# A change to a kernel

A Trainium2 kernel in raw Bass. Each change is traced through the code before it is run; then its result is given, and at the end why.

## The inputs

From the reference program:

~~~python
kernel_name = 'mk_xattn_seq_d2_seqx_r8_78e5ef'
~~~

The reference program's inputs, by name, type and shape:

~~~text
x: float32 [8, 256, 256]
ctx_2048: float32 [8, 1601, 256]
mask_Bx1xSxS2_ff0: float32 [8, 1, 256, 1601]
L0_xattn_Wq: float32 [256, 256]
L0_xattn_bq: float32 [256]
L0_xattn_Wk: float32 [256, 64]
L0_xattn_bk: float32 [64]
L0_xattn_Wv: float32 [256, 64]
L0_xattn_bv: float32 [64]
L0_xattn_Wo: float32 [256, 256]
L0_xattn_bo: float32 [256]
L0_xattn_gamma: float32 [256]
L0_xattn_beta: float32 [256]
L1_xattn_ln1_w: float32 [256]
L1_xattn_ln1_b: float32 [256]
L1_xattn_ln2_w: float32 [256]
L1_xattn_ln2_b: float32 [256]
L1_xattn_maa_x: float32 [256]
L1_xattn_maa_w1: float32 [256, 160]
L1_xattn_maa_w2: float32 [5, 32, 256]
L1_xattn_maa_stack: float32 [1, 5, 256]
L1_xattn_time_decay: float32 [256]
L1_xattn_td_w1: float32 [256, 64]
L1_xattn_td_w2: float32 [64, 256]
L1_xattn_u: float32 [32, 8, 1]
L1_xattn_Wr: float32 [256, 256]
L1_xattn_Wk: float32 [256, 256]
L1_xattn_Wv: float32 [256, 256]
L1_xattn_Wg: float32 [256, 256]
L1_xattn_Wo: float32 [256, 256]
L1_xattn_gn_w: float32 [256]
L1_xattn_gn_b: float32 [256]
L1_xattn_ffn_maa_k: float32 [256]
L1_xattn_ffn_maa_r: float32 [256]
L1_xattn_Wfk: float32 [256, 256]
L1_xattn_Wfr: float32 [256, 256]
L1_xattn_Wfv: float32 [256, 256]
~~~

## The kernel

This version passes the check below. Parts that the changes do not touch are left out, as marked.

~~~python
from contextlib import ExitStack
from math import prod
import concourse.bass as bass
from concourse import mybir
F32, BF16, I32 = mybir.dt.float32, mybir.dt.bfloat16, mybir.dt.int32
ACT, ALU, AX = mybir.ActivationFunctionType, mybir.AluOpType, mybir.AxisListType
P = 128
B, L, S, E = 8, 256, 1601, 256
NH, KV, HD = 32, 8, 8
G = NH // KV
EC, LC = E // P, L // P
NC = -(-S // P)
# ... lines 13 to 31 left out
T = TB * L
TC = T // P
# ... lines 34 to 47 stand in the diff
        self.sem, self.per = ctx.enter_context(nc.semaphore(name)), per
    def at(self, turn, k=None):
        return turn * self.per + (self.per if k is None else k)
# ... lines 51 to 65 left out
def build(nc, dram, out):
    ctx = ExitStack()
    with ctx:
        def sb(name, shape, dt=F32):
            return ctx.enter_context(nc.sbuf_tensor(name, shape, dt))
        def sig(name, per=1):
            return Signal(ctx, nc, name, per)
        k_st_d = nc.dram_tensor("k_stacked", [B, KV, NR, HD, S], BF16).ap()
        q_st_d = nc.dram_tensor("q_stacked", [B, NH, NR, HD, L], BF16).ap()
# ... lines 75 to 92 left out
        td1 = sb("td1", [P, EC, 64])
        td2 = sb("td2", [64, E])
        wsq = {n: sb("w_" + n, [P, EC, E]) for n in SQUARE_WEIGHTS}
        first_rows = sb("first_rows", [P, EC, B, 2])
        s_init = sb("s_init", [P, EC, B, HD])
# ... lines 98 to 100 left out
        x_t = sb("x_t", [P, EC, L])
# ... lines 102 to 130 left out
        xn = sb("xn", [P, LC, E])
# ... lines 132 to 136 left out
        mix = sb("mix", [P, EC, L])
# ... lines 138 to 140 left out
        xm = [sb(f"xm{n}", [P, EC, L]) for n in range(5)]
        td_h = sb("td_h", [64, L])
        k_c, r_c, g_c = (sb(n, [P, EC, L]) for n in ("k_c", "r_c", "g_c"))
        v_c = sb("v_c", [P, EC, L + 1])
        w_c = sb("w_c", [P, EC, L + 1])
        w_log = sb("w_log", [P, EC, L])
        vs = sb("vs", [P, HD, EC, L + 1])
# ... lines 148 to 151 left out
        g_tanh = mix
        rk, bonus = tmp[0], tmp[1]
        o_c, d_c, d_sq, std_o, og = xm
        xk2, xr2, kk_relu, kk_c = k_c, r_c, tmp[0], xm[0]
        rr_tanh, ff = as_rows(xm[1]), as_rows(xm[2])
        raw_v, raw_g = xm[0], xm[1]
# ... lines 158 to 160 left out
        def bank(n):
            return psum[:, n, :]
        def halves(n):
            return psum[:, n, :].rearrange("p (c l) -> p c l", c=2)
# ... lines 165 to 191 left out
        xn_ready, xt_turned, xa_ready, mix_ready = sig("xn_ready"), sig("xt_turned"), sig("xa_ready"), sig("mix_ready")
        h_done, h_ready = sig("h_done", 2), sig("h_ready", 2)
        xxx_done, xxx_used, xm_ready = sig("xxx_done", 5), sig("xxx_used", 5), sig("xm_ready", 5)
        td1_done, td1_ready, td2_done, w_log_ready, w_ready = (
            sig(n) for n in ("td1_done", "td1_ready", "td2_done", "w_log_ready", "w_ready"))
        k_done, v_done, r_done, g_done = (sig(n, 2) for n in ("k_done", "v_done", "r_done", "g_done"))
        k_ready, v_ready, r_ready, gt_ready, g_ready = (
            sig(n) for n in ("k_ready", "v_ready", "r_ready", "gt_ready", "g_ready"))
# ... lines 200 to 205 stand in the diff
        x1_done, x1_ready, xn2_ready = sig("x1_done", 2), sig("x1_ready"), sig("xn2_ready")
        xt2_turned, xa2_ready, xk2_ready, xr2_ready = (
# ... lines 208 to 215 left out
        def vec(name, c):
            n = CHANNEL_VECTORS.index(name)
            return chan[:, n, c:c + 1]
        def elements(it, lo):
            return [n if lo <= n < lo + B else None for n in (it + 2, it + 1, it, it - 1, it - 2)]
        def late_loads():
# ... lines 222 to 232 left out
            yield td1[:, :, :], c["L1_xattn_td_w1"].rearrange("(c p) n -> p c n", p=P)
            yield td2[:, :], c["L1_xattn_td_w2"]
            for n in ["Wr", "Wk", "Wfk", "Wfr", "Wfv"]:
                yield wsq[n][:, :, :], c[n + "_t"].rearrange("(c p) n -> p c n", p=P)
# ... lines 237 to 241 left out
            for j in range(HD):
                p0 = 32 * (j % 4) + 16 * (j // 4)
                yield wsq["Wo"][p0:p0 + 16, :, :], wo_rows[j]
                yield gn[p0:p0 + 16, :, :], gn_rows[j][:, at_gn:at_gn + 2, :]
            yield first_rows[:, :, :, :], c["first_rows"]
            yield s_init[:, :, :, :], c["s_init"]
# ... lines 248 to 251 left out
        def _(sp):
# ... lines 253 to 258 left out
            def load_mask(a):
                sp.wait_ge(kv_proj.sem, kv_proj.at(a))
                sp.dma_start(ctx_t[:, :, :], dram["mask"][a % B].rearrange("(c p) s -> p c s", p=P))\
                  .then_inc(mask_in.sem, 16)
            def store_k_parts(a):
                sp.wait_ge(k_low.sem, k_low.at(a))
                for r, n in enumerate(K_PARTS):
                    sp.dma_start(k_st_d[a % B][:, r], k_parts[:, n, :]).then_inc(k_out.sem, 16)
# ... lines 267 to 271 left out
            def load_stacks(n, g):
# ... lines 273 to 277 left out
                for half in range(2):
                    k0, p0 = 4 * g + 2 * half, HALF * half
                    sp.dma_start(k_stack[g][p0:p0 + DOT, :, :],
                                 k_st_d[n % B][k0:k0 + 2].rearrange("k r d s -> (r d) k s")).then_inc(stack_in[g].sem, 16)
# ... lines 282 to 291 stand in the diff
                    p0 = HALF * half + DOT
                    sp.dma_start(q_stack[g][p0:p0 + 3, :, :, :].rearrange("p t (u h) l -> p (t u) (h l)", u=2), src[half])\
                      .then_inc(shift_in[g].sem, 16)
# ... lines 295 to 298 left out
            def spread_v(c):
                sp.wait_ge(v_ready.sem, v_ready.at(c))
                if c > 0:
                    sp.wait_ge(gathered.sem, gathered.at(c - 1))
                for j in range(HD):
                    p0 = 32 * (j % 4) + 16 * (j // 4)
                    src = v_c[p0:p0 + 16, :, :].rearrange("p e l -> p (e l)").rearrange("p (a n) -> p a n", a=1)
                    sp.dma_start(vs[:, j, :, :].rearrange("p e l -> p (e l)"), src.broadcast_to([16, HD, EC * (L + 1)]))\
                      .then_inc(spread_in[j].sem, 16)
# ... lines 308 to 325 left out
            def all_turns(lo, general):
# ... lines 327 to 329 left out
                if not general:
                    load_mask(lo)
                    sp.wait_ge(cleared.sem, 1)
                store_k_parts(lo)
                store_q_parts(lo)
# ... lines 335 to 341 stand in the diff
                sp.wait_ge(q_proj.sem, q_proj.at(lo))
                load_ctx(lo + 1)
                load_x_t(lo + 1)
                for it in range(lo, hi + 2):
                    f, a, b, c, d = elements(it, lo)
                    for step in range(STEPS):
                        if general and b is not None:
                            chunk_masks(b, step)
                        if step == 0:
                            if b is not None:
                                load_stacks(b, 1)
# ... lines 353 to 388 stand in the diff
            sp.dma_start(chan[:, :, :], dram["chan"]).then_inc(early_in.sem, 16)
            sp.dma_start(ident[:, :], dram["ident"]).then_inc(early_in.sem, 16)
# ... lines 391 to 403 left out
        def _(pool):
# ... lines 405 to 418 left out
            def split_k(a):
                pool.wait_ge(kv_biased.sem, kv_biased.at(a))
                pool.wait_ge(k_out.sem, k_out.at(a - 1))
                nc.gpsimd.tensor_copy(k_parts[:, 0, :], kv32[0:64, :]).then_inc(k_high.sem, 1)
                pool.wait_ge(k_high.sem, k_high.at(a))
                nc.gpsimd.tensor_tensor(k_rest[:, :], kv32[0:64, :], k_parts[:, 0, :], ALU.subtract).then_inc(k_r1.sem, 1)
                pool.wait_ge(k_r1.sem, k_r1.at(a))
                nc.gpsimd.tensor_copy(k_parts[:, 1, :], k_rest[:, :]).then_inc(k_mid.sem, 1)
                pool.wait_ge(k_mid.sem, k_mid.at(a))
                nc.gpsimd.tensor_tensor(k_parts[:, 2, :], k_rest[:, :], k_parts[:, 1, :], ALU.subtract).then_inc(k_low.sem, 1)
# ... lines 429 to 451 left out
                  .then_inc(xb_ready.sem, 1)
            def mixed(c, n):
# ... lines 454 to 478 stand in the diff
            def prepare():
                pool.wait_ge(late_in.sem, ALL_LATE)
# ... lines 481 to 485 left out
                nc.gpsimd.tensor_scalar(block[:, :, :], block[:, :, :], 1.0 / HD, None, ALU.mult)
                for name, raw in (("Wv", raw_v), ("Wg", raw_g)):
                    for e in range(EC):
                        for m in range(EC):
                            last = nc.gpsimd.tensor_copy(
                                wsq[name][:, e, P * m:P * m + P].rearrange("p (j h) -> p j h", h=32)
# ... lines 492 to 494 left out
            def all_turns(lo):
# ... lines 496 to 498 left out
                for it in range(lo, hi + 2):
                    f, a, b, c, d = elements(it, lo)
# ... lines 501 to 504 left out
                            pool.wait_ge(weighed.sem, weighed.at(b - 1))
                        copy_v(b, 1)
# ... lines 507 to 515 stand in the diff
                        for n in range(5):
                            mixed(c, n)
                    if c is not None:
                        read_out(c)
                    if a is not None:
# ... lines 521 to 528 stand in the diff
            nc.gpsimd.memset(eps[:, 0:1], EPS0)
            nc.gpsimd.memset(eps[:, 1:2], EPS1)
# ... lines 531 to 545 left out
        def _(act):
            def project(a):
                act.wait_ge(early_in.sem, early_in.at(0))
                for n, (at, w) in enumerate(PIECE):
                    act.wait_ge(kv_proj.sem, kv_proj.at(a, n + 1))
                    nc.scalar.activation(kv32[:, at:at + w], bank(KV_FIRST[n])[:, 0:w], ACT.Identity, bias=b_kv[:, 0:1])\
# ... lines 552 to 560 left out
            def exp_tile(b, step, t):
# ... lines 562 to 566 left out
                nc.scalar.activation(probs[turn_step % NP][t][0:w, :, :], ps[t][0:w, :, :], ACT.Exp).then_inc(exped.sem, 1)
            def side(step, c, d):
                if d is not None:
                    if step == 6:
                        act.wait_ge(kk_done.sem, kk_done.at(d))
                        nc.scalar.activation(kk_relu[:, :, :], halves(6), ACT.Relu).then_inc(kk_relued.sem, 1)
                        act.wait_ge(kk_relued.sem, kk_relued.at(d))
                        nc.scalar.activation(kk_c[:, :, :], kk_relu[:, :, :], ACT.Square).then_inc(kk_ready.sem, 1)
                    if step == 10:
                        act.wait_ge(rr_done.sem, rr_done.at(d))
                        nc.scalar.activation(rr_tanh, halves(7), ACT.Tanh, scale=0.5).then_inc(rr_ready.sem, 1)
                if c is None:
                    return
                if step == 16:
                    act.wait_ge(h_done.sem, h_done.at(c))
                    nc.scalar.activation(h_a[:, :], bank(5)[:, 0:L], ACT.Tanh).then_inc(h_ready.sem, 1)
# ... lines 583 to 593 stand in the diff
                    nc.scalar.activation(w_c[:, :, 1:L + 1], w_log[:, :, :], ACT.Exp, scale=-1.0).then_inc(w_ready.sem, 1)
                if step == 30:
                    act.wait_ge(g_done.sem, g_done.at(c))
                    nc.scalar.activation(g_tanh[:, :, :], halves(7), ACT.Tanh, scale=0.5).then_inc(gt_ready.sem, 1)
# ... lines 598 to 600 left out
                if step == 42:
                    act.wait_ge(o_var.sem, o_var.at(c))
                    nc.scalar.activation(std_o[:, :, :], halves(5), ACT.Sqrt, bias=eps[:, 1:2]).then_inc(std_ready.sem, 1)
            def all_turns(lo):
                project(lo)
                for it in range(lo, lo + B + 2):
                    f, a, b, c, d = elements(it, lo)
# ... lines 608 to 620 left out
        def _(pe):
            def mm(dst, lhsT, rhs, start=True, stop=True):
                return nc.tensor.matmul(dst, lhsT, rhs, start=start, stop=stop)
            def project_kv(a, n, to):
                at, w = PIECE[n]
                pe.wait_ge(ctx_in[n].sem, ctx_in[n].at(a))
                for e in range(EC):
                    last = mm(bank(to)[:, 0:w], w_kv[:, e, :], ctx_t[:, e, at:at + w], e == 0, e == EC - 1)
                last.then_inc(kv_proj.sem, 1)
            def project_q(a, to):
                pe.wait_ge(xt_in.sem, xt_in.at(a))
                for m in range(EC):
                    for e in range(EC):
                        last = mm(halves(to)[:, m, :], w_q[:, e, P * m:P * m + P], x_t[:, e, :], e == 0, e == EC - 1)
                    last.then_inc(q_proj.sem, 1)
            def turn_v(a, part, to):
                pe.wait_ge(kv_biased.sem, kv_biased.at(a))
                chunks = range(8) if part == 0 else range(8, NC)
                for c in chunks:
                    w = WIDTH[c]
                    last = nc.tensor.transpose(bank(to)[0:w, 64 * (c % 8):64 * (c % 8) + 64], kv32[64:128, P * c:P * c + w],
# ... lines 642 to 667 left out
            def turn_shift(n, g):
                pe.wait_ge(shift_neg[g].sem, shift_neg[g].at(n))
                mm(bank(6)[0:32, 0:P], neg_shift[:, :], ident[:, :]).then_inc(shift_turned[g].sem, 1)
# ... lines 671 to 705 left out
            def turn_rows(x, to, done):
                for e in range(EC):
                    for lc in range(LC):
                        last = nc.tensor.transpose(halves(to)[:, e, P * lc:P * lc + P], x[:, lc, P * e:P * e + P],
                                                   ident[:, :])
                last.then_inc(done.sem, 1)
            def product(weight, x, to, done):
                for m in range(EC):
                    for e in range(EC):
                        last = mm(halves(to)[:, m, :], weight[:, e, P * m:P * m + P], x[:, e, :], e == 0, e == EC - 1)
                last.then_inc(done.sem, 2)
            def product_rows(x, weight, to, done):
                for lc in range(LC):
                    for e in range(EC):
                        last = mm(halves(to)[:, lc, :], x[:, e, P * lc:P * lc + P], weight[:, e, :], e == 0, e == EC - 1)
                last.then_inc(done.sem, 2)
            def mixes(c, pairs):
                for m in range(EC):
                    for f, to in pairs:
                        last = mm(halves(to)[:, m, :], w2[32 * f:32 * f + 32, P * m:P * m + P], h_a[32 * f:32 * f + 32, :])
                last.then_inc(xxx_done.sem, len(pairs))
            def gather(c, part):
                for j in range(4 * part, 4 * part + 4):
                    pe.wait_ge(y_ready.sem, y_ready.at(c, j + 1))
                    p0 = 32 * (j % 4)
                    last = mm(bank(5)[p0:p0 + 32, :], (heads_up if part else heads)[:, :], vs[:, j, :, 0:L],
                              part == 0, part == 1)
                last.then_inc(gathered.sem, 1)
            def score_rows(step, it, lo, general):
                f, a, b, c, d = elements(it, lo)
                if a is not None:
                    if step == (9 if it == lo else 3):
                        if it == lo:
# ... lines 739 to 743 left out
                        turn_v(a, 0, 5 if it == lo else 7)
                    elif step == (11 if it == lo else 7):
# ... lines 746 to 748 left out
                    elif step in A_ROUNDS:
                        r = A_ROUNDS.index(step)
# ... lines 751 to 760 left out
                if b is not None and step in B_ROUNDS:
# ... lines 762 to 770 left out
                        sub_round(b, 1, r)
                    elif r == 3:
# ... lines 773 to 781 stand in the diff
                if d is not None and step == 0:
                    pe.wait_ge(xn2_ready.sem, xn2_ready.at(d))
                    if a is not None:
                        pe.wait_ge(q_scaled.sem, q_scaled.at(a))
                    turn_rows(xn, 7, xt2_turned)
                if c is not None:
# ... lines 788 to 791 left out
                    elif step == 4:
# ... lines 793 to 795 left out
                            pe.wait_ge(prepared.sem, 1)
                        turn_rows(attn, 5, attn_turned)
# ... lines 798 to 806 stand in the diff
                            mm(halves(5)[:, 0, :], w1[:, e, 0:P], mix[:, e, :], e == 0, e == EC - 1)
                        for e in range(EC):
# ... lines 809 to 843 stand in the diff
                        pe.wait_ge(xxx_used.sem, xxx_used.at(c, 5))
                        product(wsq["Wg"], xm[4], 7, g_done)
                    elif step == 30:
                        pe.wait_ge(rk_ready.sem, rk_ready.at(c))
                        mm(bank(6), same[:, :, :], rk[:, :, :]).then_inc(rk_summed.sem, 1)
                    elif step == 36:
# ... lines 850 to 853 left out
                        else:
                            pe.wait_ge(k_ready.sem, k_ready.at(c))
                        gather(c, 0)
                        gather(c, 1)
                    elif step == 38:
# ... lines 859 to 863 left out
                        mm(bank(7), block[:, :, :], o_c[:, :, :]).then_inc(o_mean.sem, 1)
                    elif step == 40:
                        pe.wait_ge(d_squared.sem, d_squared.at(c))
                        mm(bank(5), block[:, :, :], d_sq[:, :, :]).then_inc(o_var.sem, 1)
                    elif step == 46:
# ... lines 869 to 875 left out
                        product_rows(og, wsq["Wo"], 6, x1_done)
                if d is not None:
                    if step == 4:
                        pe.wait_ge(xk2_ready.sem, xk2_ready.at(d))
                        pe.wait_ge(x1_ready.sem, x1_ready.at(d))
                        product(wsq["Wfk"], xk2, 6, kk_done)
                    elif step == 8:
# ... lines 883 to 885 left out
                        product_rows(xr2, wsq["Wfr"], 7, rr_done)
                    elif step == 10:
                        pe.wait_ge(kk_ready.sem, kk_ready.at(d))
# ... lines 889 to 900 stand in the diff
                    elif step == 30:
                        if c is not None:
                            pe.wait_ge(k_ready.sem, k_ready.at(c))
# ... lines 904 to 912 left out
                if c is not None and step == 16:
                    pe.wait_ge(h_ready.sem, h_ready.at(c))
                    if b is not None:
# ... lines 916 to 922 stand in the diff
                            if n == 0:
                                pe.wait_ge(v_kept.sem, v_kept.at(b))
# ... lines 925 to 929 left out
                    elif it == lo and step == 6:
# ... lines 931 to 933 left out
                if f is not None:
                    for n in range(NK):
# ... lines 936 to 947 left out
                        project_kv(f, n, KV_BANK[n])
# ... lines 949 to 968 left out
            def all_turns(lo, general):
                first_projection(lo, general)
                for it in range(lo, lo + B + 2):
                    f, a, b, c, d = elements(it, lo)
                    for step in range(0, STEPS, 2):
# ... lines 974 to 976 left out
                        score_rows(step - 1, it, lo, general)
# ... lines 978 to 987 left out
                            score_tile(b, step + 1, 1, general)
                        score_rows(step, it, lo, general)
                        side(step, it, lo, general)
                        if b is not None and step in DIVIDED:
                            weigh(b, step - 1)
                        if it == B and step == 10 and not general:
                            pe.wait_ge(over_counted.sem, 1)
                            mm(psum[0:1, 4, 0:1], over[:, 2:3], ones[:, :]).then_inc(over_summed.sem, 1)
            pe.wait_ge(early_in.sem, early_in.at(0))
            pe.wait_ge(cleared.sem, 1)
            pe.wait_ge(v_ones.sem, 1)
            zeros = vs[:, 0:2, :, :].rearrange("p j e l -> p (j e l)")
            mm(po, zeros[:, 0:P], zeros[:, P:P + 512]).then_inc(acc_cleared.sem, 1)
# ... lines 1001 to 1007 left out
        def _(dve):
# ... lines 1009 to 1013 left out
            def scale_q(a, at):
# ... lines 1015 to 1017 left out
                for m in range(EC):
                    last = nc.vector.tensor_scalar(q32[:, m, :], halves(at)[:, m, :], vec("bq", m), SCALE, ALU.add, ALU.mult)
                last.then_inc(q_scaled.sem, 1)
            def bias_kv(f, n, at_bank):
                at, w = PIECE[n]
                dve.wait_ge(kv_proj.sem, kv_proj.at(f, n + 1))
                if n == 0:
                    dve.wait_ge(v_turned.sem, v_turned.at(f - 1))
                    dve.wait_ge(k_low.sem, k_low.at(f - 1))
                nc.vector.tensor_scalar(kv32[:, at:at + w], bank(at_bank)[:, 0:w], b_kv[:, 0:1], None, ALU.add)\
                  .then_inc(kv_biased.sem, 1)
            def keep_v(a, part, at):
                dve.wait_ge(v_turned.sem, v_turned.at(a, part + 1))
                if a > 0:
                    dve.wait_ge(v_copied[1].sem, v_copied[1].at(a - 1))
                v = bank(at).rearrange("p (c d) -> p c d", d=KV * HD)
                if part == 0:
# ... lines 1035 to 1039 left out
            def see_mask(a, lc):
                dve.wait_ge(mask_in.sem, mask_in.at(a))
                nc.vector.tensor_reduce(mask_max[:, a, lc:lc + 1], ctx_t[:, lc, :], AX.X, ALU.max,
                                        apply_absolute_value=True).then_inc(mask_seen.sem, 1)
# ... lines 1044 to 1057 left out
            def reduce_step(n, g, r, general):
                if not general:
                    reduce_round(n, g, r)
                elif r == 3:
                    reduce_full(n, g)
# ... lines 1063 to 1088 left out
            def norm_output(b, group, at):
                g, pair = group // 2, group % 2
                dve.wait_ge(o_turned.sem, o_turned.at(b, group + 1))
                t = bank(at).rearrange("p (h c j d) -> p h c j d", h=2, c=LC, d=32)
                den = r_den[:, b % B, group, :]
                link(nc.vector.reciprocal(den.rearrange("p (u j) -> p u j", j=4),
                                          bank(at).rearrange("p (u j d) -> p u j d", j=4, d=32)[:, :, :, HD]))
                if group == 0 and b > 0:
                    dve.wait_ge(attn_turned.sem, attn_turned.at(b - 1))
                for hd in range(2):
                    for lc in range(LC):
                        u = LC * hd + lc
                        last = nc.vector.tensor_tensor(
                            attn[:, lc, P * g:P * g + P].rearrange("p (j h d) -> p j h d", h=G, d=HD)[:, :, 2 * pair + hd, :],
                            t[:, hd, lc, :, 0:HD],
                            den[:, 4 * u:4 * u + 4].rearrange("p (j d) -> p j d", d=1).broadcast_to([P, 4, HD]), ALU.mult)
# ... lines 1105 to 1114 left out
            def scaled_rows(dst, x, c, n):
                dve.wait_ge(rstd_ready.sem, rstd_ready.at(c, n + 1))
                for t in range(LC):
                    last = nc.vector.tensor_scalar(dst[:, t, :], x[:, t, :], moments[:, t, 0:1], rstd[:, t:t + 1],
                                                   ALU.subtract, ALU.mult)
                return last
            def token_differences(n, which, at, w, bias):
                for e in range(EC):
                    last = nc.vector.tensor_scalar(xa[:, e, 1:L + 1], halves(at)[:, e, :], vec(w, e), vec(bias, e),
                                                   ALU.mult, ALU.add)
                last.then_inc((xa_ready if which else xa2_ready).sem, 1)
                link(nc.vector.tensor_copy(xa[:, :, 0], first_rows[:, :, n % B, which]))
                dve.wait_ge((xa_ready if which else xa2_ready).sem, (xa_ready if which else xa2_ready).at(n))
                link(nc.vector.tensor_tensor(sx[:, :, :], xa[:, :, 0:L], xa[:, :, 1:L + 1], ALU.subtract))
            def shift_mix(dst, name, done):
                for e in range(EC):
                    last = nc.vector.scalar_tensor_tensor(dst[:, e, :], sx[:, e, :], vec(name, e), xa[:, e, 1:L + 1],
                                                          ALU.mult, ALU.add)
                last.then_inc(done.sem, 1)
            def mix_of(c, n):
                f = MIX_ORDER[n]
                at = (5, 7, 5, 7, 7)[n]
                dve.wait_ge(xxx_done.sem, xxx_done.at(c, (2, 2, 4, 4, 5)[n]))
                if n >= 2:
                    dve.wait_ge(xm_ready.sem, xm_ready.at(c, n - 1))
                for e in range(EC):
                    last = nc.vector.scalar_tensor_tensor(tmp[n % 2][:, e, :], halves(at)[:, e, :], vec(f"s{f}", e),
# ... lines 1142 to 1150 stand in the diff
            def count_over():
                low = xn[:, :, :].rearrange("p c n -> p (c n)")
# ... lines 1153 to 1160 left out
            def second_half(d):
                dve.wait_ge(xt2_turned.sem, xt2_turned.at(d))
                token_differences(d, 0, 7, "ln2_w", "ln2_b")
                shift_mix(xk2, "ffn_maa_k", xk2_ready)
            def write_out(d):
                dve.wait_ge(rr_ready.sem, rr_ready.at(d))
                dve.wait_ge(ff_done.sem, ff_done.at(d))
                nc.vector.scalar_tensor_tensor(ff, rr_tanh, 1.0, halves(6), ALU.add, ALU.mult).then_inc(ff_used.sem, 1)
# ... lines 1169 to 1171 left out
                nc.vector.scalar_tensor_tensor(y_out[:, :, :], ff, 0.5, x1[:, :, :], ALU.mult, ALU.add)\
                  .then_inc(out_ready.sem, 1)
            def all_turns(lo, general):
# ... lines 1175 to 1186 left out
                if not general:
                    see_mask(lo, 0)
                    see_mask(lo, 1)
                for r in range(4):
                    reduce_step(lo, 0, r, general)
                negate_shift(lo, 0)
                split_shift(lo, 0)
                for it in range(lo, lo + B + 2):
                    f, a, b, c, d = elements(it, lo)
                    if d is not None:
                        scaled_rows(xn, x1, d, 2).then_inc(xn2_ready.sem, 1)
                    if it == lo and a is not None:
                        for n in range(NK):
                            bias_kv(a, n, KV_SECOND[n])
# ... lines 1201 to 1203 left out
                        if not general:
                            see_mask(a, 0)
                            see_mask(a, 1)
                    if c is not None:
                        keep_output(c, 3)
                    if d is not None:
                        dve.wait_ge(xt2_turned.sem, xt2_turned.at(d))
                        token_differences(d, 0, 7, "ln2_w", "ln2_b")
                        shift_mix(xk2, "ffn_maa_k", xk2_ready)
                        shift_mix(xr2, "ffn_maa_r", xr2_ready)
                    if c is not None:
                        norm_output(c, 3, 5)
                    if it > lo and a is not None:
                        keep_v(a, 0, 7)
                    if c is not None:
                        dve.wait_ge(attn_turned.sem, attn_turned.at(c))
                        nc.vector.tensor_copy(attn_t[:, :, :], halves(5)).then_inc(attn_kept.sem, 1)
                        dve.wait_ge(xb_ready.sem, xb_ready.at(c))
                        dve.wait_ge(wo_done.sem, wo_done.at(c))
                        nc.vector.tensor_tensor(x0[:, :, :], halves(5), x_rows[:, :, :], ALU.add).then_inc(x0_ready.sem, 1)
                        dve.wait_ge(x0_ready.sem, x0_ready.at(c))
                        row_moments(x0, c, 0)
                    if it > lo and a is not None:
                        keep_v(a, 1, 6)
                    if c is not None:
                        link(scaled_rows(x0, x0, c, 0))
# ... lines 1230 to 1291 stand in the diff
                        nc.vector.scalar_tensor_tensor(g_c[:, :, :], g_tanh[:, :, :], 1.0, halves(7), ALU.add, ALU.mult)\
                          .then_inc(g_ready.sem, 1)
                        state_pass(c, 5)
                    if b is not None:
                        norm_output(b, 1, 5)
                    if c is not None:
                        dve.wait_ge(v_ready.sem, v_ready.at(c))
                        dve.wait_ge(rk_summed.sem, rk_summed.at(c))
                        nc.vector.tensor_tensor(bonus[:, :, :], halves(6), v_c[:, :, 1:L + 1], ALU.mult)\
                          .then_inc(bonus_ready.sem, 1)
# ... lines 1302 to 1319 stand in the diff
                        dve.wait_ge(gathered.sem, gathered.at(c))
                        dve.wait_ge(bonus_ready.sem, bonus_ready.at(c))
                        nc.vector.tensor_tensor(o_c[:, :, :], halves(5), bonus[:, :, :], ALU.add).then_inc(o_ready.sem, 1)
                        dve.wait_ge(o_ready.sem, o_ready.at(c))
                        dve.wait_ge(o_mean.sem, o_mean.at(c))
                        nc.vector.tensor_tensor(d_c[:, :, :], o_c[:, :, :], halves(7), ALU.subtract).then_inc(d_ready.sem, 1)
                    if b is not None:
                        keep_output(b, 2)
                    if f is not None:
                        bias_kv(f, 2, KV_BANK[2])
                        bias_kv(f, 3, KV_BANK[3])
                    if c is not None:
# ... lines 1332 to 1334 left out
                        link(nc.vector.tensor_tensor(o_c[:, :, :], d_c[:, :, :], std_o[:, :, :], ALU.mult))
                        for e in range(EC):
                            last = nc.vector.tensor_scalar(d_c[:, e, :], o_c[:, e, :], gn[:, 0, e:e + 1], gn[:, 1, e:e + 1],
                                                           ALU.mult, ALU.add)
                        link(last)
                        nc.vector.scalar_tensor_tensor(og[:, :, :], d_c[:, :, :], 0.5, g_c[:, :, :], ALU.mult, ALU.mult)\
# ... lines 1341 to 1343 left out
                    if c is not None:
                        dve.wait_ge(x1_done.sem, x1_done.at(c))
                        nc.vector.tensor_tensor(x1[:, :, :], halves(6), x0[:, :, :], ALU.add).then_inc(x1_ready.sem, 1)
# ... lines 1347 to 1356 left out
            nc.vector.memset(vs[:, 0:2, :, :], 0.0).then_inc(cleared.sem, 1)
# ... lines 1358 to 1365 left out
def kernel(**inputs):
# ... lines 1367 to 1373 left out
    channels = {"bq": a["L0_xattn_bq"], "ln1_w": l1("ln1_w"), "ln1_b": l1("ln1_b"), "ln2_w": l1("ln2_w"),
# ... lines 1375 to 1410 left out
~~~

## The check

Each version is built for the chip and then run in the instruction-level simulator with its race detector on. The run must end, and the outputs must be finite and agree with the reference within bounds. A version can fail by a data race, a semaphore race, a deadlock, NaN or inf, wrong values, a read of memory that it has not written, or a refusal by the build. The simulator fills memory that was never written with NaN and refuses most reads of bytes that still belong to an earlier tile.

## Change 1, to the kernel above

~~~diff
--- before.py
+++ after.py
@@ -34,14 +34,14 @@
 NPAIR = B // TB
 CHANNEL_VECTORS = ["bq", "ln1_w", "ln1_b", "ln2_w", "ln2_b", "maa_x", "s0", "s1", "s2", "s3", "s4",
                    "time_decay", "u", "gn_w", "gn_b", "ffn_maa_k", "ffn_maa_r"]
-MIX_ORDER = [1, 2, 0, 3, 4]
+MIX_ORDER = [2, 1, 0, 3, 4]
 SQUARE_WEIGHTS = ["Wr", "Wk", "Wv", "Wg", "Wo", "Wfk", "Wfr", "Wfv"]
 DIVIDED = (NC + 1, 3 * NC + 1)
 KV_FIRST = (7, 5, 7, 5)
 KV_SECOND = (5, 6, 5, 6)
 KV_BANK = (5, 5, 6, 7)
 KV_STEP = [32, 34, 42, 42]
-A_ROUNDS = [31, 32, 33, 34]
+A_ROUNDS = [32, 33, 34, 35]
 B_ROUNDS = [12, 13, 14, 15]
 class Signal:
     def __init__(self, ctx, nc, name, per=1):
@@ -200,6 +200,7 @@
         rk_ready, rk_summed, bonus_ready = sig("rk_ready"), sig("rk_summed"), sig("bonus_ready")
         spread_in = [sig(f"spread_in{j}", 16) for j in range(HD)]
         a_ready, s_ready, y_ready = sig("a_ready", HD), sig("s_ready", HD), sig("y_ready", HD)
+        s_begun = sig("s_begun", 2)
         gathered = sig("gathered", 2)
         o_ready, o_mean, d_ready, d_squared, o_var, std_ready, og_ready = (
             sig(n) for n in ("o_ready", "o_mean", "d_ready", "d_squared", "o_var", "std_ready", "og_ready"))
@@ -282,10 +283,11 @@
                     sp.dma_start(q_stack[g][p0:p0 + DOT, :, :, :].rearrange("p t h l -> p (t h) l"),
                                  q_st_d[n % B][4 * k0:4 * k0 + 8].rearrange("h r d l -> (r d) h l"))\
                       .then_inc(stack_in[g].sem, 16)
-            def pass_shift(n, g):
+            def shift_to_dram(n, g):
                 sp.wait_ge(shift_split[g].sem, shift_split[g].at(n))
                 sp.dma_start(shift_d[n % B, g].rearrange("t m l -> m t l"), shift_parts[:, :, :])\
                   .then_inc(shift_out[g].sem, 16)
+            def shift_to_stack(n, g):
                 sp.wait_ge(shift_out[g].sem, shift_out[g].at(n))
                 src = shift_d[n % B, g].rearrange("t (u z k) l -> z t u (k l)", z=2, k=4)
                 for half in range(2):
@@ -335,7 +337,8 @@
                 load_stacks(lo, 0)
                 if general:
                     full_masks(lo, 0)
-                pass_shift(lo, 0)
+                shift_to_dram(lo, 0)
+                shift_to_stack(lo, 0)
                 if not general:
                     sp.wait_ge(mask_seen.sem, mask_seen.at(lo))
                 sp.wait_ge(kv_proj.sem, kv_proj.at(lo))
@@ -353,36 +356,36 @@
                             if c is not None:
                                 load_x_rows(c)
                         if step == 8 and a is not None:
-                            if it == lo:
-                                store_k_parts(a)
-                                if not general:
-                                    load_mask(a)
+                            if it == lo and not general:
+                                load_mask(a)
                             store_q_parts(a)
+                            store_k_parts(a)
                         if step == 12 and d is not None and it <= hi:
                             store_out(d)
                         if general and step == 16 and b is not None:
                             full_masks(b, 1)
                         if step == 18 and b is not None:
-                            pass_shift(b, 1)
-                        if step == 18 and f is not None:
+                            shift_to_dram(b, 1)
+                        if step == 20 and c is not None:
+                            spread_v(c)
+                        if step == 20 and b is not None:
+                            shift_to_stack(b, 1)
+                        if step == 22 and f is not None:
                             if not general:
                                 sp.wait_ge(mask_seen.sem, mask_seen.at(a))
                             sp.wait_ge(kv_proj.sem, kv_proj.at(a))
                             sp.wait_ge(q_proj.sem, q_proj.at(a))
                             load_ctx(f)
                             load_x_t(f)
-                        if step == 23 and c is not None:
-                            spread_v(c)
                         if step == 26 and a is not None:
                             load_stacks(a, 0)
-                        if general and step == 35 and a is not None:
+                        if general and step == 36 and a is not None:
                             full_masks(a, 0)
                         if step == 38 and a is not None:
-                            pass_shift(a, 0)
+                            shift_to_dram(a, 0)
+                            shift_to_stack(a, 0)
                         if step == 44 and f is not None and not general:
                             load_mask(f)
-                        if step == 49 and f is not None:
-                            store_k_parts(f)
             sp.dma_start(w_kv[:, :, :], dram["w_kv"].rearrange("(c p) n -> p c n", p=P)).then_inc(early_in.sem, 16)
             sp.dma_start(b_kv[:, :], dram["b_kv"]).then_inc(early_in.sem, 16)
             sp.dma_start(w_q[:, :, :], dram["L0_xattn_Wq"].rearrange("(c p) n -> p c n", p=P)).then_inc(early_in.sem, 16)
@@ -454,25 +457,18 @@
                 pool.wait_ge(xxx_used.sem, xxx_used.at(c, n + 1))
                 nc.gpsimd.tensor_tensor(xm[MIX_ORDER[n]][:, :, :], tmp[n % 2][:, :, :], xa[:, :, 1:L + 1], ALU.add)\
                   .then_inc(xm_ready.sem, 1)
-            def first_state(c, j0):
-                for j in range(j0, j0 + HD // 2):
+            def first_state(c, part):
+                j0, j1 = HD // 2 * part, HD // 2 * (part + 1)
+                for j in range(j0, j1):
                     pool.wait_ge(spread_in[j].sem, spread_in[j].at(c))
-                nc.gpsimd.tensor_copy(vs[:, j0:j0 + HD // 2, :, 0],
-                                      s_init[:, :, c % B, j0:j0 + HD // 2].rearrange("p e j -> p j e"))
-            def key_value(c, j):
-                nc.gpsimd.tensor_tensor(vs[:, j, :, 1:L + 1], k_c[:, :, :], vs[:, j, :, 1:L + 1], ALU.mult)\
-                  .then_inc(a_ready.sem, 1)
+                nc.gpsimd.tensor_copy(vs[:, j0:j1, :, 0], s_init[:, :, c % B, j0:j1].rearrange("p e j -> p j e"))\
+                  .then_inc(s_begun.sem, 1)
             def read_out(c):
-                pool.wait_ge(k_ready.sem, k_ready.at(c))
                 first_state(c, 0)
-                key_value(c, 0)
-                key_value(c, 1)
                 pool.wait_ge(r_ready.sem, r_ready.at(c))
                 for j in range(HD):
-                    if j + 2 == HD // 2:
-                        first_state(c, HD // 2)
-                    if j + 2 < HD:
-                        key_value(c, j + 2)
+                    if j == 2:
+                        first_state(c, 1)
                     pool.wait_ge(s_ready.sem, s_ready.at(c, j + 1))
                     nc.gpsimd.tensor_tensor(vs[:, j, :, 0:L], r_c[:, :, :], vs[:, j, :, 0:L], ALU.mult)\
                       .then_inc(y_ready.sem, 1)
@@ -507,9 +503,8 @@
                     if c is not None:
                         add_bo(c)
                     if a is not None:
-                        if it == lo:
-                            split_k(a)
                         split_q(a)
+                        split_k(a)
                     if c is not None:
                         root(c, 0)
                         root(c, 1)
@@ -521,8 +516,6 @@
                         pool.wait_ge(v_kept.sem, v_kept.at(a))
                         pool.wait_ge(weighed.sem, weighed.at(b, HALF_STEPS))
                         copy_v(a, 0)
-                    if f is not None:
-                        split_k(f)
                     if it == 0:
                         prepare()
             nc.gpsimd.memset(heads_up[:, 0:16], 0.0)
@@ -583,11 +576,11 @@
                     nc.scalar.activation(h_b[:, :], bank(5)[0:32, L:2 * L], ACT.Tanh).then_inc(h_ready.sem, 1)
                 if step == 20:
                     act.wait_ge(td1_done.sem, td1_done.at(c))
-                    nc.scalar.activation(td_h[:, :], bank(6)[0:64, 0:L], ACT.Tanh).then_inc(td1_ready.sem, 1)
+                    nc.scalar.activation(td_h[:, :], bank(7)[0:64, 0:L], ACT.Tanh).then_inc(td1_ready.sem, 1)
                 if step == 22:
                     act.wait_ge(td2_done.sem, td2_done.at(c))
                     for e in range(EC):
-                        last = nc.scalar.activation(w_log[:, e, :], halves(5)[:, e, :], ACT.Exp, bias=vec("time_decay", e))
+                        last = nc.scalar.activation(w_log[:, e, :], halves(6)[:, e, :], ACT.Exp, bias=vec("time_decay", e))
                     last.then_inc(w_log_ready.sem, 1)
                     act.wait_ge(w_log_ready.sem, w_log_ready.at(c))
                     act.wait_ge(cleared.sem, 1)
@@ -773,9 +766,9 @@
                         full_rounds(b, 1)
                 if c is not None and step == 21:
                     pe.wait_ge(td1_ready.sem, td1_ready.at(c))
-                    pe.wait_ge(xxx_used.sem, xxx_used.at(c, 3))
+                    pe.wait_ge(v_ready.sem, v_ready.at(c))
                     for m in range(EC):
-                        last = mm(halves(5)[:, m, :], td2[:, P * m:P * m + P], td_h[:, :])
+                        last = mm(halves(6)[:, m, :], td2[:, P * m:P * m + P], td_h[:, :])
                     last.then_inc(td2_done.sem, 1)
             def side(step, it, lo, general):
                 f, a, b, c, d = elements(it, lo)
@@ -798,9 +791,6 @@
                     elif step == 6:
                         pe.wait_ge(attn_kept.sem, attn_kept.at(c))
                         product_rows(attn_t, w_o, 5, wo_done)
-                    elif step == 12:
-                        pe.wait_ge(xn_ready.sem, xn_ready.at(c))
-                        turn_rows(xn, 5, xt_turned)
                     elif step == 14:
                         pe.wait_ge(mix_ready.sem, mix_ready.at(c))
                         for e in range(EC):
@@ -809,35 +799,34 @@
                             last = mm(halves(5)[0:32, 1, :], w1[:, e, P:160], mix[:, e, :], e == 0, e == EC - 1)
                         last.then_inc(h_done.sem, 2)
                     elif step == 18:
-                        pe.wait_ge(xxx_used.sem, xxx_used.at(c, 2))
-                        mixes(c, [(0, 5), (3, 7)])
                         pe.wait_ge(xm_ready.sem, xm_ready.at(c, 1))
                         if b is not None:
                             pe.wait_ge(shift_kept[1].sem, shift_kept[1].at(b))
                         elif d is not None:
                             pe.wait_ge(ff_used.sem, ff_used.at(d))
+                        product(wsq["Wv"], xm[2], 6, v_done)
+                        pe.wait_ge(xm_ready.sem, xm_ready.at(c, 2))
+                        pe.wait_ge(xxx_used.sem, xxx_used.at(c, 2))
                         for e in range(EC):
-                            last = mm(bank(6)[0:64, 0:L], td1[:, e, :], xm[1][:, e, :], e == 0, e == EC - 1)
+                            last = mm(bank(7)[0:64, 0:L], td1[:, e, :], xm[1][:, e, :], e == 0, e == EC - 1)
                         last.then_inc(td1_done.sem, 1)
                     elif step == 20:
-                        pe.wait_ge(xm_ready.sem, xm_ready.at(c, 2))
                         pe.wait_ge(td1_ready.sem, td1_ready.at(c))
-                        product(wsq["Wv"], xm[2], 6, v_done)
+                        mixes(c, [(0, 5), (3, 7)])
                     elif step == 22:
+                        pe.wait_ge(xm_ready.sem, xm_ready.at(c, 3))
+                        product(wsq["Wk"], xm[0], 5, k_done)
+                    elif step == 24:
                         pe.wait_ge(xxx_used.sem, xxx_used.at(c, 4))
                         for m in range(EC):
                             last = mm(halves(7)[:, m, :], w2_last[:, P * m:P * m + P], h_b[:, :])
                         last.then_inc(xxx_done.sem, 1)
-                    elif step == 24:
-                        pe.wait_ge(xm_ready.sem, xm_ready.at(c, 3))
-                        pe.wait_ge(w_log_ready.sem, w_log_ready.at(c))
-                        product(wsq["Wk"], xm[0], 5, k_done)
                     elif step == 26:
                         pe.wait_ge(xm_ready.sem, xm_ready.at(c, 4))
                         if b is not None:
                             pe.wait_ge(o_normed.sem, o_normed.at(b, 1))
                         else:
-                            pe.wait_ge(v_ready.sem, v_ready.at(c))
+                            pe.wait_ge(w_log_ready.sem, w_log_ready.at(c))
                         product(wsq["Wr"], xm[3], 6, r_done)
                     elif step == 28:
                         pe.wait_ge(xm_ready.sem, xm_ready.at(c, 5))
@@ -889,12 +878,15 @@
                         if a is not None:
                             pe.wait_ge(v_kept.sem, v_kept.at(a))
                         product_rows(kk_c, wsq["Wfv"], 6, ff_done)
+                if c is not None and step == 10:
+                    pe.wait_ge(xn_ready.sem, xn_ready.at(c))
+                    turn_rows(xn, 5, xt_turned)
                 if b is not None:
                     if step == 16:
                         turn_shift(b, 1)
-                    elif step == 22:
+                    elif step == 24:
                         if c is not None:
-                            pe.wait_ge(v_ready.sem, v_ready.at(c))
+                            pe.wait_ge(w_log_ready.sem, w_log_ready.at(c))
                         else:
                             pe.wait_ge(shift_kept[1].sem, shift_kept[1].at(b))
                         turn_output(b, 0, 6)
@@ -916,7 +908,7 @@
                         pe.wait_ge(sub_reduced[1].sem, sub_reduced[1].at(b))
                     elif d is not None:
                         pe.wait_ge(rr_ready.sem, rr_ready.at(d))
-                    mixes(c, [(1, 5), (2, 7)])
+                    mixes(c, [(2, 5), (1, 7)])
                 if a is not None:
                     if it == lo and step in (2, 4):
                         for n in (step - 2, step - 1):
@@ -1142,9 +1134,13 @@
                                                           sx[:, e, :], ALU.add, ALU.mult)
                 last.then_inc(xxx_used.sem, 1)
             def state_pass(c, j):
+                dve.wait_ge(spread_in[j].sem, spread_in[j].at(c))
+                nc.vector.tensor_tensor(vs[:, j, :, 1:L + 1], k_c[:, :, :], vs[:, j, :, 1:L + 1], ALU.mult)\
+                  .then_inc(a_ready.sem, 1)
                 dve.wait_ge(a_ready.sem, a_ready.at(c, j + 1))
                 if j == 0:
                     dve.wait_ge(w_ready.sem, w_ready.at(c))
+                dve.wait_ge(s_begun.sem, s_begun.at(c, 2 * j // HD + 1))
                 flat = vs[:, j, :, :].rearrange("p e l -> p (e l)")
                 nc.vector.tensor_tensor_scan(flat, w_c[:, :, :].rearrange("p e l -> p (e l)"), flat, 0.0, ALU.mult, ALU.add)\
                   .then_inc(s_ready.sem, 1)
@@ -1230,62 +1226,59 @@
                         link(nc.vector.tensor_tensor(x0[:, :, :], x0[:, :, :], rows[:, 1:2, :].broadcast_to([P, LC, E]), ALU.mult))
                         link(nc.vector.tensor_tensor(x0[:, :, :], x0[:, :, :], rows[:, 2:3, :].broadcast_to([P, LC, E]), ALU.add))
                         row_moments(x0, c, 1)
-                    if it > lo and a is not None and not general:
-                        see_mask(a, 0)
                     if it == B and not general:
                         count_over()
                         raise_flag()
                     if c is not None:
                         scaled_rows(xn, x0, c, 1).then_inc(xn_ready.sem, 1)
+                    if it > lo and a is not None and not general:
+                        see_mask(a, 0)
                     if d is not None:
                         write_out(d)
+                    if c is not None:
+                        dve.wait_ge(xt_turned.sem, xt_turned.at(c))
+                        token_differences(c, 1, 5, "ln1_w", "ln1_b")
+                        shift_mix(mix, "maa_x", mix_ready)
                     if b is not None:
                         reduce_step(b, 1, 0, general)
-                    if c is not None:
-                        dve.wait_ge(xt_turned.sem, xt_turned.at(c))
-                        token_differences(c, 1, 5, "ln1_w", "ln1_b")
+                    if it > lo and a is not None and not general:
+                        see_mask(a, 1)
                     if b is not None:
                         reduce_step(b, 1, 1, general)
                         keep_output(b, 0)
-                    if c is not None:
-                        shift_mix(mix, "maa_x", mix_ready)
-                    if b is not None:
                         reduce_step(b, 1, 2, general)
                         reduce_step(b, 1, 3, general)
                         negate_shift(b, 1)
-                    if it > lo and a is not None and not general:
-                        see_mask(a, 1)
-                    if b is not None:
                         split_shift(b, 1)
                     if c is not None:
-                        for n in range(4):
-                            mix_of(c, n)
+                        mix_of(c, 0)
+                        mix_of(c, 1)
                         dve.wait_ge(v_done.sem, v_done.at(c))
                         if c > 0:
                             for j in range(HD):
                                 dve.wait_ge(spread_in[j].sem, spread_in[j].at(c - 1))
                         nc.vector.tensor_copy(v_c[:, :, 1:L + 1], halves(6)).then_inc(v_ready.sem, 1)
+                        mix_of(c, 2)
+                        mix_of(c, 3)
+                        dve.wait_ge(k_done.sem, k_done.at(c))
+                        nc.vector.tensor_copy(k_c[:, :, :], halves(5)).then_inc(k_ready.sem, 1)
+                        dve.wait_ge(k_ready.sem, k_ready.at(c))
+                        state_pass(c, 0)
                         mix_of(c, 4)
+                        state_pass(c, 1)
                     if b is not None:
                         norm_output(b, 0, 6)
-                    if c is not None:
-                        dve.wait_ge(k_done.sem, k_done.at(c))
-                        nc.vector.tensor_copy(k_c[:, :, :], halves(5)).then_inc(k_ready.sem, 1)
-                        state_pass(c, 0)
-                    if b is not None:
                         keep_output(b, 1)
                     if c is not None:
-                        state_pass(c, 1)
+                        state_pass(c, 2)
                         dve.wait_ge(r_done.sem, r_done.at(c))
                         nc.vector.tensor_copy(r_c[:, :, :], halves(6)).then_inc(r_ready.sem, 1)
                         dve.wait_ge(r_ready.sem, r_ready.at(c))
-                        dve.wait_ge(k_ready.sem, k_ready.at(c))
                         dve.wait_ge(xm_ready.sem, xm_ready.at(c, 5))
                         for e in range(EC):
                             last = nc.vector.scalar_tensor_tensor(rk[:, e, :], r_c[:, e, :], vec("u", e), k_c[:, e, :],
                                                                   ALU.mult, ALU.mult)
                         last.then_inc(rk_ready.sem, 1)
-                        state_pass(c, 2)
                         state_pass(c, 3)
                         state_pass(c, 4)
                         dve.wait_ge(gt_ready.sem, gt_ready.at(c))
@@ -1302,18 +1295,19 @@
                         state_pass(c, 6)
                     if a is not None:
                         reduce_step(a, 0, 0, general)
-                    if c is not None:
-                        state_pass(c, 7)
-                    if a is not None:
-                        reduce_step(a, 0, 1, general)
                     if f is not None:
                         bias_kv(f, 0, KV_BANK[0])
                     if a is not None:
+                        reduce_step(a, 0, 1, general)
+                    if c is not None:
+                        state_pass(c, 7)
+                    if a is not None:
                         reduce_step(a, 0, 2, general)
+                    if f is not None:
+                        bias_kv(f, 1, KV_BANK[1])
+                    if a is not None:
                         reduce_step(a, 0, 3, general)
                         negate_shift(a, 0)
-                    if f is not None:
-                        bias_kv(f, 1, KV_BANK[1])
                     if a is not None:
                         split_shift(a, 0)
                     if c is not None:
~~~

### Trace

1. Inventory of the diff, in order.
- `MIX_ORDER` swaps its first two entries. `A_ROUNDS` moves one step later.
- New semaphore `s_begun`, per 2.
- `pass_shift` is split into `shift_to_dram` and `shift_to_stack`, with both called at the two group 0 places.
- SP: `store_k_parts` moves from step 49 for f to step 8 for a; `spread_v` goes from 23 to 20; `shift_to_stack(b, 1)` runs after it; the context loads go from 18 to 22; `full_masks(a, 0)` from 35 to 36.
- Pool: `first_state` takes a part and increments `s_begun`; `key_value` and the `k_ready` wait are removed; `split_k(a)` runs every turn and `split_k(f)` is gone.
- ACT: `td_h` reads bank 7, `w_log` reads bank 6.
- PE: td2 goes to bank 6, td1 to bank 7; Wv, mixes, Wk and the last mix are reordered; `turn_rows(xn, 5, ...)` moves from 12 to 10; `turn_output(b, 0, 6)` moves from 22 to 24; the pairs become `(2, 5), (1, 7)`.
- DVE: `state_pass` now does the k·v multiply and waits on `spread_in`, `a_ready` and `s_begun`; masks, mixes, `k_c`, the state passes and the bias calls are reordered.

2. Do the mix banks agree with the new order? `at = (5, 7, 5, 7, 7)[n]`. For n=0, f=2 reads bank 5; for n=1, f=1 reads bank 7. PE writes `mixes(c, [(2, 5), (1, 7)])`. For n=2 and n=3, f=0 and f=3 take `(0, 5), (3, 7)`. The pairing holds. `xm[MIX_ORDER[n]]` puts xm[2] at xm_ready 1, as Wv waits for, and xm[1] at 2, as td1 waits for.

3. Bank 7 at PE step 18: td1 waits `xxx_used.at(c, 2)`, so mix 1 has been read. ACT reads `bank(7)[0:64, 0:L]` into `td_h`, and the step 20 mixes wait `td1_ready` before overwriting bank 7. Bank 5 was released by the same `xxx_used` 2. Both are ordered.

4. Bank 6: Wv is written at step 18 and DVE copies it to `v_c`. td2 at row 21 waits `v_ready.at(c)` before writing there. ACT reads bank 6 and signals `w_log_ready`, on which `turn_output(b, 0, 6)` waits when c exists. Wr waits on `o_normed` 1, or on `w_log_ready` without b. Wk at step 22 goes to bank 5 after xm_ready 3, and mixed(c, 2) itself waits for xxx_used 3. No bank overlap appears.

5. Does `kv32` survive the move of `split_k`? `split_k(a)` waits `kv_biased.at(a)`. The next overwrite, `bias_kv(f, 0, ...)`, waits `k_low.at(f - 1)`, and f-1 is a. Its last `kv32` read precedes `k_low` through `k_r1`. `k_parts` is guarded by `k_out.at(a - 1)`. That guard suffices for the shown part.

6. `vs` writers of a turn ahead of the scan: SP broadcasts the whole rows, DVE multiplies columns 1 to L after `spread_in[j].at(c)`, and Pool writes column 0 after its own spread wait. The scan reads both, after `a_ready` and `s_begun`. The columns are disjoint, so the data side is covered. The operands are all SBUF, legal for DVE and for Pool's copy.

7. Who supplies `s_begun`, and when? Its only increment is in `first_state`, called only from `read_out`. The Pool turn reads `for n in range(5): mixed(c, n)`, then `if c is not None: read_out(c)`. So all five mixed calls precede `first_state(c, 0)` in Pool's program.

8. Each call starts with `pool.wait_ge(xxx_used.sem, xxx_used.at(c, n + 1))`. At c=0 the values are 1, 2, 3, 4, 5. A wait in an engine's instruction stream holds everything behind it; the Trainium skill's architecture page gives each engine its own stream, and the GPSIMD, ScalarE and VectorE queues are strict FIFO by its PSUM page. Pool cannot reach `read_out(0)` before xxx_used is 5.

9. Who raises xxx_used to 5? Only `mix_of`, once per call. The DVE order in the turn with c=0 (it = lo+1 = 1):
- mix_of 0, mix_of 1: xxx_used 2.
- the `v_c` copy; mix_of 2, mix_of 3: xxx_used 4.
- the `k_c` copy and `k_ready`.
- `state_pass(c, 0)`.
- `mix_of(c, 4)`: xxx_used 5.

10. `state_pass(0, 0)` for j=0: wait `spread_in[0].at(0)` = 16, multiply, wait `a_ready` 1, wait `w_ready` 1, then `dve.wait_ge(s_begun.sem, s_begun.at(c, 2 * j // HD + 1))`. With HD=8 that is 0 // 8 + 1 = 1, so the value is 0·2+1 = 1. `s_begun` is still 0.

11. Could the waits before it fail to be reached? The spread at SP step 20 waits only on `v_ready` and, for c=0, no `gathered`. `w_ready` comes from ACT step 22 after td2, for which PE row 21 needs `v_ready` and `td1_ready`. `k_done` comes at PE step 22 from xm_ready 3. Nothing among them needs mix 4, so DVE arrives at the `s_begun` wait.

12. Closing the circle: DVE holds for s_begun ≥ 1; Pool holds in mixed(0, 4) for xxx_used ≥ 5, with 4 counted; the fifth increment lies behind DVE's wait. PE's step 24 supplies xxx_done 5, which DVE has not got as far as consuming. No other engine increments `s_begun` or `xxx_used`. The omitted lines cannot supply an increment of the new semaphore: it is created by this diff, and all additions are printed there. Earlier code had mix_of 4 before `state_pass(c, 0)` and no `s_begun` wait.

13. Remaining places: `spread_v(c)` ahead of `shift_to_stack(b, 1)` adds, for c=0, only the wait on `v_ready`, which precedes the circle. `xn` is turned at step 10 after `xn_ready`, and bank 5's previous contents were read into `x0` before that signal. The `k_c` write follows `k_done`, issued after PE's step 4 reads of its alias `xk2`. None of these gives an earlier failure.

14. Weighing: the DVE and Pool cycle through `s_begun` and `xxx_used` occurs on every schedule at the first turn that has c. No race was found among the printed lines before it. The forecast is a hang at c=0.

Verdict before the run: it deadlocks (chance of passing: 3 in 100).

### Result

The version deadlocked.

~~~text
DeadlockException: Deadlock detected!
simulate(): machine quiescent with 33 timeline(s) still parked — deadlock:
  core 0 I-220: parked on SemWait { wait: SyncWait { sync_type: semaphore, id: 146, ant_name: Some("shift_split0"), wait_mode: sem_ge_imm, wait_value: Some(3), wait_reg: None }, receive_overhead_ns: 0 }
  core 0 I-2260: parked on SemWait { wait: SyncWait { sync_type: semaphore, id: 173, ant_name: Some("xxx_used"), wait_mode: sem_ge_imm, wait_value: Some(5), wait_reg: None }, receive_overhead_ns: 35 }
  core 0 I-34993: parked on SemWait { wait: SyncWait { sync_type: semaphore, id: 203, ant_name: Some("s_begun"), wait_mode: sem_ge_imm, wait_value: Some(1), wait_reg: None }, receive_overhead_ns: 7 }
  core 0 I-3829: parked on SemWait { wait: SyncWait { sync_type: semaphore, id: 152, ant_name: Some("scored"), wait_mode: sem_ge_imm, wait_value: Some(161), wait_reg: None }, receive_overhead_ns: 8 }
  core 0 I-9242: parked on SemWait { wait: SyncWait { sync_type: semaphore, id: 157, ant_name: Some("o_normed"), wait_mode: sem_ge_imm, wait_value: Some(5), wait_reg: None }, receive_overhead_ns: 29 }
[cut]
~~~

## Trying a fix

Step 12 names this circle: `xxx_used` 5 is Pool's wait in `mixed(0, 4)`, and `s_begun` 1 is DVE's in `state_pass(0, 0)`. The repair must supply `first_state(c, 0)` before `mixed(c, 4)`; doing so on Pool keeps the new DVE order.

~~~diff
--- before.py
+++ after.py
@@ -465,5 +465,4 @@
                   .then_inc(s_begun.sem, 1)
             def read_out(c):
-                first_state(c, 0)
                 pool.wait_ge(r_ready.sem, r_ready.at(c))
                 for j in range(HD):
@@ -509,6 +508,8 @@
                         root(c, 0)
                         root(c, 1)
-                        for n in range(5):
+                        for n in range(4):
                             mixed(c, n)
+                        first_state(c, 0)
+                        mixed(c, 4)
                     if c is not None:
                         read_out(c)
~~~

After `mixed(c, 3)`, Pool waits only for the first four spreads, which follow `v_ready`; none needs the fifth mix. `s_begun` still rises twice per turn, and its second increment follows `s_ready` 2, so the counts hold. Column 0 remains guarded through `spread_in` and `gathered`. A second fault in the rearranged banks or rounds, partly in left-out lines, could have been hidden behind the early hang and is the main risk. Chance of passing: 77 in 100.

The patched version deadlocked.

~~~text
DeadlockException: Deadlock detected!
simulate(): machine quiescent with 45 timeline(s) still parked — deadlock:
  core 0 I-14702: parked on DeviceAcquire { device: Engine { engine: PE, component: WAIT_STAGE }, role: OTHER, parts: DeviceParts { mask: 65535, mode: 0 } }
  core 0 I-14702: parked on SemWait { wait: SyncWait { sync_type: semaphore, id: 166, ant_name: Some("xn_ready"), wait_mode: sem_ge_imm, wait_value: Some(8), wait_reg: None }, receive_overhead_ns: 29 }
  core 0 I-14703: parked on DeviceAcquire { device: Engine { engine: PE, component: WAIT_STAGE }, role: OTHER, parts: DeviceParts { mask: 65535, mode: 0 } }
  core 0 I-14704: parked on DeviceAcquire { device: Engine { engine: PE, component: WAIT_STAGE }, role: OTHER, parts: DeviceParts { mask: 65535, mode: 0 } }
[cut]
~~~

### A second try, on top of the first

The first fault is gone: the run now reaches turn `it = 8`. It had hidden another one. `xn_ready` 8 is `xn_ready.at(7)`, for which PE waits in `side` at step 10, where the change moved `turn_rows(xn, 5, xt_turned)` from step 12. PE's matmul for `over_summed` comes after that call of `side`. At `it == B` DVE runs `count_over()` and `raise_flag()` before it signals `xn_ready`; `raise_flag`, left out, likely waits for `over_summed`. Each then holds the other. The message is cut before any DVE wait. The repair can place the flag's matmul ahead of the turn of `xn`. Step 8 does that. Signalling `xn_ready` before `count_over` would expose `xn`, its `low` view, to being overwritten.

~~~diff
--- before.py
+++ after.py
@@ -984,5 +984,5 @@
                         if b is not None and step in DIVIDED:
                             weigh(b, step - 1)
-                        if it == B and step == 10 and not general:
+                        if it == B and step == 8 and not general:
                             pe.wait_ge(over_counted.sem, 1)
                             mm(psum[0:1, 4, 0:1], over[:, 2:3], ones[:, :]).then_inc(over_summed.sem, 1)
~~~

PE has issued `wo_done` at step 6, so DVE can reach `count_over` while PE waits for `over_counted` at step 8; the matmul then precedes the wait for `xn_ready`. With `it == 8`, `b` is absent, so no weighing should contest bank 4. The counts do not change. The risks are a wait inside the left-out `count_over` that needs later PE work, and a race or wrong value that the deadlocks hid. Chance of passing: 85 in 100.

The patched version passed the check.

The patched version passes, which bears out both orders: `first_state` ahead of `mixed(c, 4)`, and the flag's matmul ahead of the turn of `xn`. It cures both faults, gives up no part of the change, and was not run on a chip. Pool's `mixed(c, 4)` now also waits for the first four spreads. The first try run alone still deadlocked, and the second was tried only on top of the first.

One saying is too strong. "The repair must supply `first_state(c, 0)` before `mixed(c, 4)`": `mix_of(c, 4)` ahead of `state_pass(c, 0)` would break that circle too. The second try rests on left-out lines, since the body of `raise_flag` is not printed.

## Why change 1 failed

A wait holds everything behind it in its engine's program; the skill gives each engine its own instruction stream. The semaphores are hardware ones, so a chip would hang too; not run.

Before the change, `mix_of(c, 4)` stood ahead of `state_pass(c, 0)`, and no pass waited for Pool's column 0 by `s_begun`. The same rule decides the second stop: within one step PE calls `side` before the flag's block, so a wait moved from step 12 to step 10 passes in front of that matmul.

The trace in hindsight. The forecast was right, and by the real cause of the first stop. Steps 7 to 12 decided it: they follow the sole producer of `s_begun` and the count of `xxx_used` to the end, and they hold. The result shows c = 0 as the place, as step 14 said.

The bank and buffer checks of steps 2 to 6 are not proved by a deadlocked run; the patched version keeps those lines and passed. Step 5 limited its `k_parts` claim to the printed part.

The trace missed a second deadlock, at it = B. Step 13 looked at `turn_rows(xn, 5, xt_turned)` in step 10 for `xn_ready` and for bank 5, but did not compare the move with the `over_counted` wait and the `over_summed` matmul, which PE issues after `side` at step 10. The first try's run stopped there, and moving that block to step 8 removed the stop. That DVE was held inside `raise_flag` remains likely only, as its body is left out.

To carry over. When a wait is added or moved earlier on one engine, list what that engine issues after it, and what stands before the awaited increment on the other engine. Check whether any of those waits needs a signal from that list, in the first turn and also in a turn with its own extra block, such as it = B.
